# A change to a kernel

A Trainium2 kernel in raw Bass. Each change is traced through the code before it is run; then its result is given, and at the end why.

## The inputs

From the reference program:

~~~python
kernel_name = 'mk_adj_preln_d2_adj_512_3db684'
~~~

The reference program's inputs, by name, type and shape:

~~~text
x: float32 [4096, 512]
adj: float32 [4096, 4096]
L0_gnn_W: float32 [8, 512, 64]
L0_gnn_a_origin: float32 [8, 64]
L0_gnn_a_dst: float32 [8, 64]
L1_gnn_Wks: float32 [8, 512, 64]
L1_gnn_Wqs: float32 [8, 512, 64]
L1_gnn_Wvs: float32 [8, 512, 64]
L1_gnn_Wo: float32 [8, 64, 512]
~~~

## The kernel

This version passes the check below. Parts that the changes do not touch are left out, as marked.

~~~python
import concourse.bass as bass
from concourse import mybir
from contextlib import ExitStack
F32 = mybir.dt.float32
BF16 = mybir.dt.bfloat16
FP16 = mybir.dt.float16
FP8 = mybir.dt.float8e4
U8 = mybir.dt.uint8
U16 = mybir.dt.uint16
ALU = mybir.AluOpType
ACT = mybir.ActivationFunctionType
AX = mybir.AxisListType
RMAX = bass.bass_isa.ReduceOp.max
P = 128
N = 4096
D = 512
H = 8
HD = D // H
NT = N // P
FC = D // P
PAIRS = H // 2
BLK = 512
NB = N // BLK
TB = BLK // P
CH = 4
KC = NT // CH
CW = N // CH
EPS = 1e-5
HEADROOM0 = 60.0
NARROW = 9.0
MX_TOP = 32768.0
E_TOP = 16384.0
HEADROOM1 = 60.0
W_TOP = 64.0
EDGE = 2.0
EDGE_BYTE = 64
AB = 3
HALVES = 2
SB = 3
PB = 4
OB = 2
OWN = (5, 9, 11, 15, 17, 19, 25, 29, 31)
SHARED = [k for k in range(N // P) if k not in OWN]
BLOCKED = -2.0 ** 120
KB = 1024
def graph_layers(nc, x, adj, w0, a_dst, wk, wq, wv, wo, out):
    ctx = ExitStack()
    with ctx:
        def sb(name, shape, dt):
            return ctx.enter_context(nc.sbuf_tensor(name, shape, dt))
        def sem(name):
            return ctx.enter_context(nc.semaphore(name))
        adjt_dram = nc.dram_tensor("adjt_dram", [NT, P, N], U8, kind="Internal").ap()
        x1_dram = nc.dram_tensor("x1_dram", [N, D], F32, kind="Internal").ap()
        w_dram = nc.dram_tensor("w_dram", [4, P, 2 * FC * D], FP16, kind="Internal").ap()
        q_dram = nc.dram_tensor("q_dram", [NB, PAIRS, P, 2 * BLK], FP16, kind="Internal").ap()
# ... lines 57 to 59 left out
        def part(region, at, nbytes, dt):
            return region[:, at // 4:(at + nbytes) // 4].bitcast(dt)
# ... lines 62 to 95 left out
        mask = part(wide, 64 * KB, 16 * KB, U8).rearrange("p (t g n w) -> p t g n w", t=TB, g=NT // 2, w=2)
# ... lines 97 to 134 left out
        bank = [ctx.enter_context(nc.psum_tensor(f"bank{i}", [P, BLK], F32)) for i in range(6, 8)]
        score = [ctx.enter_context(nc.psum_tensor(f"score{i}", [P, 2, BLK], F32)) for i in range(SB)]
        bank = [sc[:, e, :] for sc in score for e in range(2)] + [b[:, :] for b in bank]
        AHEAD = 2
        EARLY = NT - TB
# ... lines 140 to 175 left out
        mask_in = [sem(f"mask_in{c}") for c in range(CH)]
        s_ready, s_exp, p_masked, pv_done, den_done = (sem(n) for n in ("s_ready", "s_exp", "p_masked", "pv_done", "den_done"))
        divided, ot_high = sem("divided"), sem("ot_high")
        pool_added, sums_joined = sem("pool_added"), sem("sums_joined")
# ... lines 180 to 182 left out
        last_divided, last_high, last_low = sem("last_divided"), sem("last_high"), sem("last_low")
        out_stored = [sem(f"out_stored{b}") for b in range(2)]
        CONSTS = 8 + len(OWN)
        PRODUCTS = [(a, b, c) for c in range(FC) for a, b in ((0, 0), (0, 1), (1, 0))]
        STEPS = PAIRS * NT
        POOL_ADDS = len(SHARED) - 1
        def shared_place(k):
            return k // NT * len(SHARED) + SHARED.index(k % NT)
        def own_place(k):
            return k // NT * len(OWN) + OWN.index(k % NT)
        def shared_tile(place):
            return place // len(SHARED) * NT + SHARED[place % len(SHARED)]
        def own_tile(place):
            return place // len(OWN) * NT + OWN[place % len(OWN)]
        assert len(SHARED) * PAIRS % PB == 0 and len(OWN) * PAIRS % OB == 0 and all(k % 2 for k in OWN)
        LEAD = 4
        JOIN, SUM_UP, INVERT, DIVIDE, HIGH, LOW = 1, 3, (6, 8, 10, 13), 14, 16, 17
        after = {20: 0, 22: 1, 26: 2, 28: 3}
        ring = []
        for k in range(STEPS):
            ring.append(("scores", k))
            if k in after:
                ring.append(("output", after[k]))
        TOGETHER = 2
        assert len(ring) % SB == 0 and len(ring) % TOGETHER == 0
        assert all(at % TOGETHER == 1 for at, (kind, k) in enumerate(ring) if kind == "scores" and k % NT in OWN)
        def projected(g, idx, s):
            if idx < PAIRS:
                return keys[:, s, idx, bass.ds(g * BLK, BLK)]
            return qst[:, idx - PAIRS, s, :]
        x_rows = x.rearrange("(a p b) d -> a b p d", p=P, b=2)
        adj_rows = adj.rearrange("(a p b) n -> a b p n", p=P, b=2)
        out_rows = out.rearrange("(a p b) d -> a b p d", p=P, b=2)
        GROUPS = [(0, 1), (1, 2), (2, TB)] + [(t, t + TB) for t in range(TB, NT, TB)]
        PACK_AT = {(NB - 4 + i // 3, 1 + i % 3): i for i in range(3 * CH - 1)}
        TURN_AT = {(NB - 3, 0): (0, 0), (NB - 3, 3): (0, 1), (NB - 2, 2): (1, 0), (NB - 1, 0): (1, 1), (NB - 1, 3): (2, 0)}
        def settled(engine):
            engine.sem_inc(waits_passed, 1)
        block = ctx.enter_context(nc.Block())
        @block.sync
        def _(sp):
            for r in range(PAIRS):
                sp.sem_inc(q_out[r], 16)
            for g in range(NB):
                sp.dma_start(nodes[:, g * TB:(g + 1) * TB, :].rearrange("p (a b) d -> p a b d", b=2),
                             x[g * BLK:(g + 1) * BLK, :].rearrange("(a p b) d -> p a b d", p=P, b=2)).then_inc(x_in[min(g, 2 * AHEAD)], 16)
                if g == 0:
                    for c in range(FC):
                        sp.dma_start(w0_sb[:, c, :].rearrange("p (h d) -> p h d", h=H),
                                     w0[:, c * P:(c + 1) * P, :].rearrange("h p d -> p h d")).then_inc(w0_in, 16)
                    sp.dma_start(adst, a_dst.rearrange("(o h) d -> o (h d)", o=1).broadcast_to([P, D])).then_inc(adst_in, 16)
            for m, w in enumerate((wq, wk, wv, wo)):
                for c in range(FC):
# ... lines 236 to 240 left out
            def load_adj(n, c):
                sp.wait_ge(c_cast, CH * n + c + 1)
                sp.dma_start(adjf[:, c, :], adj_rows[n // 2, n % 2, :, c * CW:(c + 1) * CW]).then_inc(adj_in[c], 16)
            def load_x(t):
                if t == 1:
                    sp.wait_ge(b_val, len(GROUPS))
                    sp.wait_ge(e_hi, 1)
                    sp.wait_ge(e_low, 1)
                sp.wait_ge(c_x1, t + 1)
                sp.dma_start(xt[:, t % 2, :], x_rows[t // 2, t % 2, :, :]).then_inc(xt_in[t % 2], 16)
            def store_adjt(n):
                sp.wait_ge(looped, n + 1)
                sp.dma_start(adjt_dram[n, :, :], turned_bytes[:, n % AB, :]).then_inc(adjt_out[n % AB], 16)
            def store_x1(t):
                sp.wait_ge(c_x1, 2 + t + 1)
                sp.dma_start(x1_dram[t * P:(t + 1) * P, :], nodes[:, t, :]).then_inc(x1_out if t < EARLY else x1_last_out, 16)
            for c in range(CH):
                load_adj(0, c)
            def store_split(m):
                sp.wait_ge(w_lo, m + 1)
                sp.dma_start(w_dram[m, :, :], wsplit[:, m, :, :].rearrange("p s n -> p (s n)")).then_inc(w_out, 16)
# ... lines 262 to 272 left out
            def load_split(dst, m, s):
                sp.dma_start(dst.rearrange("p s c n -> p (s c n)"), w_dram[m, :, :]).then_inc(s, 16)
            def load_projections():
                sp.wait_ge(w_out, 16 * 4)
                sp.wait_ge(c_cast, CH + CH * NT)
                load_split(wq_sb, 0, wq_in)
                load_split(wk_sb, 1, wk_in)
                for b in range(AB):
                    for h in range(HALVES):
                        sp.wait_ge(turned_in[b][h], 16 * ((NT - 1 - b) // AB + 1))
                load_split(wv_sb, 2, wv_in)
# ... lines 284 to 297 left out
            def store_q(g, r):
                sp.wait_ge(d_lo, 2 + g * 8 + PAIRS + r + 1)
                settled(sp)
                sp.dma_start(q_dram[bass.ds(g, 1), r, :, :].rearrange("o p n -> (o p) n"),
                             qst[:, r, :, :].rearrange("p s n -> p (s n)")).then_inc(q_out[r], 16)
            def load_q(qb, r):
                sp.wait_ge(s_ready, STEPS * qb + NT * (r + 1))
                settled(sp)
                sp.dma_start(qs[r].rearrange("p s n -> p (s n)"),
                             q_dram[bass.ds(qb, 1), r, :, :].rearrange("o p n -> (o p) n")).then_inc(q_in[r], 16)
            def load_mask(qb, c):
                sp.wait_ge(p_masked, STEPS * qb + STEPS - NT + KC * (c + 1))
                settled(sp)
                sp.dma_start(mask_all[:, :, c * KC:(c + 1) * KC, :].rearrange("p t k n -> p t (k n)"),
                             adjt_dram[bass.ds(qb * TB, TB), :, c * CW:(c + 1) * CW].rearrange("t p n -> p t n")
                             ).then_inc(mask_in[c], 16)
            with sp.Fori(0, NB - 1) as g:
                for r in range(PAIRS):
# ... lines 316 to 328 left out
            def load_block(qb):
                load_q(qb, 0)
                load_q(qb, 1)
                load_q(qb, 2)
                for c in range(CH - 1):
                    load_mask(qb, c)
                load_q(qb, 3)
                load_mask(qb, CH - 1)
            def load_x1(qb, r):
                sp.wait_ge(out_stored[r % 2], 16 * (2 * qb + r // 2 + 1))
                settled(sp)
                sp.dma_start(xo[:, r % 2, :], x1_dram[bass.ds(qb * BLK + r * P, P), :]).then_inc(xo_in[r % 2], 16)
            def store_out(qb, r):
                sp.wait_ge(out_ready, TB * qb + r + 1)
                settled(sp)
                sp.dma_start(out_rows[bass.ds(qb * (TB // 2) + r // 2, 1), r % 2, :, :].rearrange("o p d -> (o p) d"), xo[:, r % 2, :]).then_inc(out_stored[r % 2], 16)
            def finish_block(qb):
                load_x1(qb, 0)
                load_x1(qb, 1)
                store_out(qb, 0)
                load_x1(qb, 2)
                store_out(qb, 1)
                load_x1(qb, 3)
                store_out(qb, 2)
                store_out(qb, 3)
# ... lines 354 to 359 left out
            load_x1(NB - 1, 1)
            sp.wait_ge(pv_done, PB + STEPS * NB)
            for r in range(2, TB):
                row = (NB - 1) * BLK + r * P
# ... lines 364 to 372 left out
        def _(pool):
# ... lines 374 to 380 left out
            for kt in OWN:
                nc.gpsimd.memset(vscale[:, kt:kt + 1], float(EDGE_BYTE)).then_inc(consts_ready, 1)
            for m in (identf, identb):
                nc.gpsimd.affine_select(out=m[:, :], in_=m[:, :], compare_op=ALU.not_equal, fill=1.0, base=0,
# ... lines 385 to 391 left out
            nc.gpsimd.partition_all_reduce(ext_all[:, :], ext[:, :], P, RMAX).then_inc(ext_all_done, 1)
            nc.gpsimd.tensor_tensor(small[:, 58:59], eps_c, eps_c, ALU.mult).then_inc(pool_back, 1)
            pool.sem_inc(d_sq, 4)
            with pool.Fori(0, NB) as g:
                for idx in range(8):
                    pool.wait_ge(d_hi, g * 8 + idx + 1)
                    pool.wait_ge(d_nrm, g * 8 + idx + 1)
                    high = projected(g, idx, 0)
                    nc.gpsimd.tensor_tensor(sq[:, idx % 2, :], high, high, ALU.mult).then_inc(d_sq, 1)
            pool.sem_inc(pool_added, POOL_ADDS)
            for qb in range(NB):
                for r in range(PAIRS):
                    pair = PAIRS * qb + r
                    for n in range(1, len(SHARED)):
                        k = r * NT + SHARED[n]
                        pool.wait_ge(p_masked, STEPS * (qb + 1) + k + 1)
                        if n == 1:
                            pool.wait_ge(sums_joined, pair + 1)
                            nc.gpsimd.tensor_tensor(pool_sum, prob[:, (shared_place(k) - 1) % PB, :, :],
                                                    prob[:, shared_place(k) % PB, :, :], ALU.add).then_inc(pool_added, 1)
                        else:
                            pool.wait_ge(pool_added, POOL_ADDS * (pair + 1) + n - 1)
                            nc.gpsimd.tensor_tensor(pool_sum, pool_sum, prob[:, shared_place(k) % PB, :, :], ALU.add).then_inc(pool_added, 1)
        @block.scalar
        def _(act):
            act.wait_ge(consts_ready, CONSTS)
            act.sem_inc(a_mx, 2)
            def std_a(g):
                act.wait_ge(aggr_done, TB * (g + 1))
                settled(act)
                nc.scalar.activation(std[:, bass.ds(g * TB, TB)], mv[:, bass.ds(g * TB, TB), 1], ACT.Sqrt, bias=eps_c).then_inc(std_done, 1)
            def norm_a(g, j):
                t = g * TB + j
                if j == 0:
                    act.wait_ge(nmr_done, g + 1)
                act.wait_ge(a_tr, t + 1)
                nc.scalar.activation(ha[:, j, :], nodes[:, bass.ds(t, 1), :].rearrange("p o d -> p (o d)"), ACT.Relu,
                                     bias=nmr[:, bass.ds(t, 1)], scale=rstd[:, bass.ds(t, 1)]).then_inc(a_h, 1)
# ... lines 430 to 449 left out
            def turn(n, h):
                b = n % AB
                act.wait_ge(c_pack, CH * n + CH // HALVES * (h + 1))
                if n >= AB:
                    act.wait_ge(c_mm, 2 + n - AB + 1)
                    act.wait_ge(adjt_out[b], 16 * (n // AB))
                per = NT // 2 // HALVES
                nc.scalar.dma_start(turned[:, b, h * per:(h + 1) * per, :], packed[:, h, :], transpose=True).then_inc(turned_in[b][h], 16)
# ... lines 458 to 502 left out
            def norm_tile(t, j):
                act.wait_ge(d_tr, t + 1)
                nc.scalar.activation(hd[:, j % 2, :], nodes[:, bass.ds(t, 1), :].rearrange("p o d -> p (o d)"), ACT.Relu,
                                     bias=nmr[:, bass.ds(t, 1)], scale=rstd[:, bass.ds(t, 1)]).then_inc(d_h, 1)
# ... lines 507 to 539 left out
            act.sem_inc(o_copied, 1)
            def copy_attention(qb, r, first=False):
                if r == 0 and not first:
                    act.wait_ge(wo_done, TB * qb)
                act.wait_ge(pv_done, PB + STEPS * qb + (r + 1) * NT)
                nc.scalar.copy(ot[:, r, :], bank[6]).then_inc(o_copied, 1)
            def attention_high(qb, r):
                act.wait_ge(divided, PAIRS * qb + r + 1)
                nc.scalar.copy(ot_pair[:, r, 0, :], bank[7]).then_inc(ot_high, 1)
            def flip(qb, kt):
                act.wait_ge(mask_in[kt // KC], 16 * (qb + 1))
                nc.scalar.activation(mask[:, :, kt // 2, :, kt % 2], mask[:, :, kt // 2, :, kt % 2], ACT.Copy, bias=float(EDGE_BYTE), scale=-1.0).then_inc(flipped, 1)
            def exps(qb, first):
                for at, (kind, k) in enumerate(ring):
                    if kind == "output":
                        continue
                    if k + LEAD in OWN:
                        flip(qb, k + LEAD)
                    act.wait_ge(s_ready, STEPS * (qb + 1) + k + 1)
                    sc = score[at % SB][:, :, :]
                    if k % NT in OWN:
                        place = own_place(k)
                        used = own_tile(place - OB)
                        if place >= OB or not first:
                            act.wait_ge(pv_done, PB + STEPS * qb + used + 1)
                        nc.scalar.activation(own_prob[place % OB], sc, ACT.Exp, bias=neg_shift, scale=alpha).then_inc(own_exp, 1)
                    nc.scalar.activation(sc, sc, ACT.Exp, bias=neg_shift, scale=alpha).then_inc(s_exp, 1)
                    if k % NT == 1 and k > NT:
                        copy_attention(qb, k // NT - 1, first)
                    elif k == 1 and not first:
                        copy_attention(qb - 1, PAIRS - 1)
                    if k % NT == HIGH and k > NT:
                        attention_high(qb, k // NT - 1)
                    elif k == HIGH and not first:
                        attention_high(qb - 1, PAIRS - 1)
            exps(0, True)
            for qb in range(1, NB):
                exps(qb, False)
            act.wait_ge(pv_done, PB + STEPS * NB)
            nc.scalar.copy(last_values, bank[6]).then_inc(o_copied, 1)
            for j in range(TB):
                cols = slice(j * P, (j + 1) * P)
                act.wait_ge(last_divided, j + 1)
                nc.scalar.copy(ot_pair[:, PAIRS - 1, 0, cols], last_values[:, cols]).then_inc(last_high, 1)
        @block.vector
        def _(dve):
# ... lines 586 to 592 left out
            def stats_a(g):
                for j in range(TB):
                    t = g * TB + j
                    nc.vector.bn_stats(stats[:, j, :], nodes[:, bass.ds(t, 1), :].rearrange("p o d -> p (o d)")).then_inc(stats_done, 1)
                for j in range(TB):
                    t = g * TB + j
                    dve.wait_ge(stats_done, t + 1)
                    settled(dve)
                    nc.vector.bn_aggr(mva[:, j, :], stats[:, j, :]).then_inc(mva_done, 1)
                dve.wait_ge(mva_done, TB * (g + 1))
                nc.vector.tensor_copy(mv[:, bass.ds(g * TB, TB), :], mva[:, :, :]).then_inc(aggr_done, TB)
            def factors_a(g):
                cols = bass.ds(g * TB, TB)
                dve.wait_ge(std_done, g + 1)
                settled(dve)
                nc.vector.reciprocal(rstd[:, cols], std[:, cols]).then_inc(rstd_done, 1)
                dve.wait_ge(rstd_done, g + 1)
                settled(dve)
                nc.vector.scalar_tensor_tensor(out=nmr[:, cols], in0=mv[:, cols, 0], scalar=-1.0, in1=rstd[:, cols],
                                               op0=ALU.mult, op1=ALU.mult).then_inc(nmr_done, 1)
            def copy_ha(t, j):
                dve.wait_ge(a_tr, TB + t + 1)
                dve.wait_ge(a_mm, t + 1)
                nc.vector.tensor_copy(hta[:, j % 2, :, :], bank[j % 2].rearrange("p (c n) -> p c n", c=FC)).then_inc(a_ht, 1)
            def logits_a(t, j):
                dve.wait_ge(a_mx, 2 + t + 1)
                nc.vector.tensor_tensor(prod[:, j % 2, :], nodes[:, bass.ds(t, 1), :].rearrange("p o d -> p (o d)"),
                                        adst, ALU.mult).then_inc(a_prod, 1)
                nc.vector.tensor_reduce(mabs[:, bass.ds(t, 1)], nodes[:, bass.ds(t, 1), :].rearrange("p o d -> p (o d)"),
                                        AX.X, ALU.max, apply_absolute_value=True).then_inc(a_mabs, 1)
                dve.wait_ge(a_prod, t + 1)
                nc.vector.tensor_reduce(tall[:, bass.ds(t, 1), :].rearrange("p o h -> p (o h)"),
                                        prod[:, j % 2, :].rearrange("p (h d) -> p h d", h=H), AX.X, ALU.add).then_inc(a_t, 1)
# ... lines 626 to 644 left out
            def edges_of(n, c):
                dve.wait_ge(adj_in[c], 16 * (n + 1))
                if CH * n + c >= 2:
                    dve.wait_ge(c_pack, CH * n + c - 1)
                nc.vector.tensor_scalar(edges[:, c % 2, :], adjf[:, c, :], 0.0, float(EDGE_BYTE), ALU.is_gt, ALU.mult).then_inc(c_cast, 1)
            def pack(n, c):
                h, at = c // (CH // HALVES), c % (CH // HALVES)
                if n and at == 0:
                    dve.wait_ge(turned_in[(n - 1) % AB][h], 16 * ((n - 1) // AB + 1))
                dve.wait_ge(c_cast, CH + CH * n + c + 1)
                pairs = edges[:, c % 2, :].rearrange("p (n w) -> p n w", w=2)
                nc.vector.scalar_tensor_tensor(out=packed[:, h, at * (CW // 2):(at + 1) * (CW // 2)], in0=pairs[:, :, 1], scalar=256.0,
                                               in1=pairs[:, :, 0], op0=ALU.mult, op1=ALU.add).then_inc(c_pack, 1)
            def pack_tile(n):
                for c in range(CH):
                    edges_of(n, c)
                    if c:
                        pack(n, c - 1)
                pack(n, CH - 1)
# ... lines 664 to 688 left out
            def norm_factors(n, a, b):
                dve.wait_ge(std_done, n)
                nc.vector.reciprocal(rstd[:, a:b], std[:, a:b]).then_inc(rstd_done, 1)
                dve.wait_ge(rstd_done, n)
                nc.vector.scalar_tensor_tensor(out=nmr[:, a:b], in0=mv[:, a:b, 0], scalar=-1.0, in1=rstd[:, a:b],
                                               op0=ALU.mult, op1=ALU.mult).then_inc(nmr_done, 1)
# ... lines 695 to 715 left out
            def weigh(g):
                a, b = GROUPS[g]
                v = nodes[:, a:b, :].rearrange("p t (h d) -> p (t h) d", h=H)
                e = expt[:, a:b, :].rearrange("p t (h o) -> p (t h) o", o=1).broadcast_to([P, (b - a) * H, HD])
                nc.vector.scalar_tensor_tensor(out=v, in0=v, scalar=mx_scale, in1=e, op0=ALU.mult, op1=ALU.mult).then_inc(b_val, 1)
            def rest(g, high, out, done):
                a, b = GROUPS[g]
                nc.vector.tensor_tensor(out[:, a:b, :], nodes[:, a:b, :], high[:, a:b, 0, :], ALU.subtract).then_inc(done, 1)
# ... lines 724 to 764 left out
            def set_loops(t):
                dve.wait_ge(c_first, t + 1)
                own = adjt_bytes[:, t % AB, t // 2, :, t % 2]
                nc.vector.tensor_tensor(own, own, loops[:, :], ALU.max).then_inc(looped, 1)
# ... lines 769 to 794 left out
            def copy_ht(g, j, u, two=0):
                t = g * TB + j
                dve.wait_ge(d_tr, 2 + t + 1)
                ht = bank[two + j % 2].rearrange("p (c n) -> p c n", c=FC)
                nc.vector.tensor_copy(htd[:, u, 0, :, j * P:(j + 1) * P], ht).then_inc(d_ht_hi, 1)
                dve.wait_ge(d_ht_hi, t + 1)
                nc.vector.tensor_tensor(htd[:, u, 1, :, j * P:(j + 1) * P], ht, htd[:, u, 0, :, j * P:(j + 1) * P],
                                        ALU.subtract).then_inc(d_ht, 1)
# ... lines 803 to 819 left out
            def norms(g, idx):
                kind = 1 if idx < PAIRS else 0
                dve.wait_ge(d_nrm, 2 + g * 8 + idx + 1)
                nc.vector.tensor_reduce(norm_max[:, bass.ds(g * 8 + kind * PAIRS + idx % PAIRS, 1)],
                                        bank[6 + idx % 2], AX.X, ALU.max).then_inc(d_nmax, 1)
            def project(g, u, last):
                if not last:
                    for j in range(TB):
                        copy_ht(g + 1, j, 1 - u)
                for idx in range(8):
                    dve.wait_ge(d_hi, g * 8 + idx + 1)
                    settled(dve)
                    nc.vector.tensor_tensor(projected(g, idx, 1), bank[4 + idx % 2], projected(g, idx, 0), ALU.subtract).then_inc(d_lo, 1)
                    if idx >= 2:
                        norms(g, idx - 2)
                norms(g, 6)
                norms(g, 7)
# ... lines 837 to 842 left out
            for kind in range(2):
                nc.vector.tensor_reduce(nm2[:, kind:kind + 1],
                                        norm_max.rearrange("p (g k r) -> p k g r", g=NB, k=2)[:, kind, :, :],
                                        AX.XY, ALU.max).then_inc(d_nm2, 1)
            nc.vector.scalar_tensor_tensor(out=alpha, in0=wmax_all[:, 0:1], scalar=1.0 / (HD ** 0.5 * W_TOP * W_TOP),
                                           in1=wmax_all[:, 1:2], op0=ALU.mult, op1=ALU.mult).then_inc(d_alpha, 1)
            dve.wait_ge(d_nm2_turned, 1)
            nc.vector.tensor_reduce(nm2_max, bank[7][0:2, 0:P], AX.X, ALU.max).then_inc(d_nm2_max, 1)
            dve.wait_ge(d_nm2_max, 1)
            nc.vector.tensor_scalar(nm2_two, identf[0:2, 0:2], nm2_max, None, ALU.mult).then_inc(d_nm2_max, 1)
            dve.wait_ge(d_nm2_sent, 1)
            nc.vector.tensor_copy(nm2_all, bank[7][:, P:P + 2]).then_inc(d_nm2_all, 1)
            dve.wait_ge(d_nm2_all, 1)
            nc.vector.tensor_tensor(s_prod, nm2_all[:, 0:1], nm2_all[:, 1:2], ALU.mult).then_inc(d_sprod, 1)
            dve.wait_ge(d_alpha, 1)
            dve.wait_ge(d_root, 1)
            nc.vector.scalar_tensor_tensor(out=neg_shift, in0=s_root, scalar=-1.0, in1=alpha, op0=ALU.mult, op1=ALU.mult).then_inc(d_alpha, 1)
            dve.wait_ge(d_alpha, 2)
            nc.vector.tensor_scalar(neg_shift, neg_shift, HEADROOM1, 0.0, ALU.add, ALU.min).then_inc(d_shift, 1)
            dve.sem_inc(ot_done, 1)
            dve.sem_inc(sums_joined, 1)
            def add_own(qb, k, sc):
                pair = PAIRS * qb + k // NT
                if k % NT == OWN[0]:
                    dve.wait_ge(den_done, pair + 1)
                    nc.vector.tensor_scalar(own_sum, sc, float(EDGE_BYTE), None, ALU.mult).then_inc(p_masked, 1)
                else:
                    dve.wait_ge(p_masked, STEPS * (qb + 1) + own_tile(own_place(k) - 1) + 1)
                    nc.vector.scalar_tensor_tensor(out=own_sum, in0=sc, scalar=float(EDGE_BYTE), in1=own_sum,
                                                   op0=ALU.mult, op1=ALU.add).then_inc(p_masked, 1)
            def join(qb, r):
                dve.wait_ge(p_masked, STEPS * (qb + 1) + NT * r + OWN[-1] + 1)
                dve.wait_ge(pool_added, POOL_ADDS * (PAIRS * qb + r + 2))
                nc.vector.tensor_tensor(own_sum, own_sum, pool_sum, ALU.add).then_inc(sums_joined, 1)
            def invert(qb, r, j):
                if j == 0:
                    dve.wait_ge(den_done, 1 + PAIRS * qb + r + 1)
                part_of = bank[7][:, j * P:(j + 1) * P]
                nc.vector.reciprocal(part_of, part_of).then_inc(rden_done, 1)
            def divide(qb, r):
                dve.wait_ge(rden_done, TB * (PAIRS * qb + r + 1))
                dve.wait_ge(o_copied, 1 + PAIRS * qb + r + 1)
                nc.vector.tensor_tensor(bank[7], ot[:, r, :], bank[7], ALU.mult).then_inc(divided, 1)
            def attention_low(qb, r):
                dve.wait_ge(ot_high, PAIRS * qb + r + 1)
                nc.vector.tensor_tensor(ot_pair[:, r, 1, :], bank[7], ot_pair[:, r, 0, :], ALU.subtract).then_inc(ot_done, 1)
            def add_x1(qb, r, src):
                dve.wait_ge(wo_done, TB * qb + r + 1)
                dve.wait_ge(xo_in[r % 2], 16 * (2 * qb + r // 2 + 1))
                nc.vector.scalar_tensor_tensor(out=xo[:, r % 2, :], in0=src, scalar=out_over, in1=xo[:, r % 2, :],
                                               op0=ALU.mult, op1=ALU.add).then_inc(out_ready, 1)
            def masks(qb, first):
                for at, (kind, k) in enumerate(ring):
                    if kind == "output":
                        if not first:
                            add_x1(qb - 1, k, score[at % SB][:, 0, :])
                        continue
                    r, kt = k // NT, k % NT
                    if r == 0 and kt % KC == 0:
                        dve.wait_ge(mask_in[kt // KC], 16 * (qb + 1))
                    dve.wait_ge(s_exp, STEPS * qb + k + 1)
                    if kt in OWN:
                        add_own(qb, k, score[at % SB][:, :, :])
                    else:
                        place = shared_place(k)
                        used = shared_tile(place - PB)
                        if place >= PB or not first:
                            dve.wait_ge(pv_done, PB + STEPS * qb + used + 1)
                        dve.wait_ge(pool_added, POOL_ADDS * (PAIRS * qb + used // NT + 1) + max(SHARED.index(used % NT), 1))
                        nc.vector.tensor_tensor(prob[:, place % PB, :, :].rearrange("p h (t n) -> p h t n", t=TB),
                                                score[at % SB][:, :, :].rearrange("p h (t n) -> p h t n", t=TB),
                                                mask[:, :, kt // 2, :, kt % 2].unsqueeze(1).broadcast_to([P, 2, TB, P]), ALU.mult).then_inc(p_masked, 1)
                    if r or not first:
                        done = (qb, r - 1) if r else (qb - 1, PAIRS - 1)
                        if kt == JOIN:
                            join(*done)
                        if kt in INVERT:
                            invert(*done, INVERT.index(kt))
# ... lines 921 to 927 left out
            def divide_last(j):
                cols = slice(j * P, (j + 1) * P)
                dve.wait_ge(rden_done, TB * (PAIRS * NB - 1) + j + 1)
                dve.wait_ge(o_copied, 1 + PAIRS * NB)
                nc.vector.tensor_tensor(last_values[:, cols], last_values[:, cols], bank[7][:, cols], ALU.mult).then_inc(last_divided, 1)
            def low_last(j):
                cols = slice(j * P, (j + 1) * P)
                dve.wait_ge(last_high, j + 1)
                nc.vector.tensor_tensor(ot_pair[:, PAIRS - 1, 1, cols], last_values[:, cols], ot_pair[:, PAIRS - 1, 0, cols],
                                        ALU.subtract).then_inc(last_low, 1)
            def add_x1_last(r):
                dve.wait_ge(wo_done, TB * (NB - 1) + r + 1)
                if r < 2:
                    dve.wait_ge(xo_in[r], 16 * (2 * (NB - 1) + 1))
                else:
                    dve.wait_ge(xo_last_in[r - 2], 16)
                rows = xo[:, r, :] if r < 2 else xo_last[:, r - 2, :]
                nc.vector.scalar_tensor_tensor(out=rows, in0=score[r // 2][:, r % 2, :], scalar=out_over, in1=rows,
                                               op0=ALU.mult, op1=ALU.add).then_inc(out_ready, 1)
            for j in range(TB):
                invert(NB - 1, PAIRS - 1, j)
# ... lines 949 to 956 left out
        def _(pe):
# ... lines 958 to 966 left out
            def transpose_a(t, j):
                pe.wait_ge(a_h, t + 1)
                pe.wait_ge(a_ht, t + 1)
                for c in range(FC):
                    last = nc.tensor.transpose(bank[j % 2][:, c * P:(c + 1) * P], ha[:, j % TB, c * P:(c + 1) * P], identf[:, :])
                last.then_inc(a_tr, 1)
            def block_a(g, more):
                for j in range(TB):
                    t = g * TB + j
                    if more or j < 2:
                        transpose_a(t + 2, j + 2)
                    pe.wait_ge(a_ht, 2 + t + 1)
                    pe.wait_ge(a_mx, t + 1)
                    for c in range(FC):
                        last = nc.tensor.matmul(bank[2 + j % 2], hta[:, j % 2, c, :], w0_sb[:, c, :], start=c == 0, stop=c == FC - 1)
                    last.then_inc(a_mm, 1)
# ... lines 983 to 988 left out
            def gather(t, k, first, last_k, emx_parts, e_parts, parts):
                u = t % AB
                w = adjt[:, u, k // 2, :, k % 2]
                for s in range(parts):
                    nc.tensor.matmul(bank[u], w, emx_parts[:, k, s, :], start=first and s == 0, stop=last_k and s == parts - 1)
                return nc.tensor.matmul(bank[AB + u][:, 0:3 * H], w, e_parts[:, k, :, :].rearrange("p s h -> p (s h)"),
                                        start=first, stop=last_k)
            def turned_there(t, h):
                pe.wait_ge(turned_in[t % AB][h], 16 * (t // AB + 1))
# ... lines 998 to 1019 left out
            def transpose_d(g, j, two=0):
                t = g * TB + j
                pe.wait_ge(d_h, t + 1)
                pe.wait_ge(d_ht, t + 1)
                for c in range(FC):
                    last = nc.tensor.transpose(bank[two + j % 2][:, c * P:(c + 1) * P], hd[:, j % 2, c * P:(c + 1) * P], identf[:, :])
                last.then_inc(d_tr, 1)
            UNDER = range(64 // 3, 72 // 3)
            TURN_D = (12, 14, 21, 25)
# ... lines 1029 to 1045 left out
            def attend_all(*how):
                attend_three(*how)
                for t in range(AB, NT):
                    attend(t, *how)
# ... lines 1050 to 1055 left out
            def norm(g, idx):
                pe.wait_ge(d_sq, 4 + g * 8 + idx + 1)
                pe.wait_ge(d_nmax, g * 8 + idx + 1)
                nc.tensor.matmul(bank[6 + idx % 2], headones[:, :], sq[:, idx % 2, :], start=True, stop=True).then_inc(d_nrm, 1)
# ... lines 1060 to 1099 left out
            pe.sem_inc(den_done, 1)
            pe.wait_ge(d_vout, 2 + NT)
            pe.wait_ge(d_lo, 2 + 8 * NB)
            pe.wait_ge(wo_in, 16)
            pe.wait_ge(blocker_ready, 1)
            def scores(qb, k, buf):
                r, kt = k // NT, k % NT
                if kt == 0:
                    pe.wait_ge(q_in[r], 16 * (qb + 1))
                for n, (ks, s) in enumerate(((0, 0), (0, 1), (1, 0))):
                    for e in range(2):
                        rows = slice(e * HD, (e + 1) * HD)
                        last = nc.tensor.matmul(score[buf][:, e, :], keys[rows, ks, r, kt * P:(kt + 1) * P],
                                                qs[r][rows, s, :], start=n == 0, stop=n == 2 and kt not in OWN)
                if kt not in OWN:
                    last.then_inc(s_ready, 1)
            def block_out(qb, k, buf):
                r, kt = k // NT, k % NT
                if r == 0:
                    pe.wait_ge(flipped, len(OWN) * qb + OWN.index(kt) + 1)
                    settled(pe)
                for e in range(2):
                    for f in range(2):
                        cols = slice(f * HD, (f + 1) * HD)
                        last = nc.tensor.matmul(score[buf][cols, e, :], blocker[:, cols], mask_float[:, :, kt // 2, :, kt % 2], start=False, stop=True)
                last.then_inc(s_ready, 1)
            def output(qb, r, buf):
                pe.wait_ge(ot_done, 1 + PAIRS * (qb + 1))
                for n, (os, ws, c) in enumerate(PRODUCTS):
                    last = nc.tensor.matmul(score[buf][:, 0, :], ot_pair[:, c, os, r * P:(r + 1) * P], wo_sb[:, ws, c, :],
                                            start=n == 0, stop=n == len(PRODUCTS) - 1)
                last.then_inc(wo_done, 1)
            def values(qb, k):
                r, kt = k // NT, k % NT
                if kt == 0:
                    pe.wait_ge(o_copied, PAIRS * qb + r + 1)
                if kt in OWN:
                    place = own_place(k)
                    pe.wait_ge(own_exp, len(OWN) * PAIRS * qb + place + 1)
                    p = own_prob[place % OB]
                else:
                    pe.wait_ge(p_masked, STEPS * (qb + 1) + k + 1)
                    p = prob[:, shared_place(k) % PB, :, :]
                for e in range(2):
                    last = nc.tensor.matmul(bank[6][e * HD:(e + 1) * HD, :],
                                            nodes[:, kt, (2 * r + e) * HD:(2 * r + e + 1) * HD],
                                            p[:, e, :], start=kt == 0, stop=kt == NT - 1)
                last.then_inc(pv_done, 1)
            def denominators(qb, r):
                pe.wait_ge(ot_done, PAIRS * qb + r + 1)
                pe.wait_ge(sums_joined, 1 + PAIRS * qb + r + 1)
                for e in range(2):
                    last = nc.tensor.matmul(bank[7][e * HD:(e + 1) * HD, :], onesf[:, 0:HD], own_sum[:, e, :], start=True, stop=True)
                last.then_inc(den_done, 1)
            def slot_free(qb, first, at):
                before, k = ring[at - SB]
                if before == "scores":
                    if at >= SB or not first:
                        pe.wait_ge(p_masked, STEPS * (qb + 1 if at >= SB else qb) + k + 1)
                elif not first:
                    pe.wait_ge(out_ready, TB * (qb - 1) + k + 1)
            def place(qb, first, at):
                kind, k = ring[at]
                if kind == "scores":
                    scores(qb, k, at % SB)
                elif not first:
                    output(qb - 1, k, at % SB)
            def gather(qb, first, at):
                kind, k = ring[at]
                if kind != "scores" or at < 0 and first:
                    return
                of = qb if at >= 0 else qb - 1
                values(of, k)
                if k % NT == SUM_UP and k > NT:
                    denominators(of, k // NT - 1)
                elif k == SUM_UP and not first:
                    denominators(of - 1, PAIRS - 1)
            def largest_norms():
                pe.wait_ge(d_nm2, 2)
                nc.tensor.transpose(bank[7][0:2, 0:P], nm2, identf[:, :]).then_inc(d_nm2_turned, 1)
                pe.wait_ge(d_nm2_max, 2)
                nc.tensor.matmul(bank[7][:, P:P + 2], onesf[0:2, :], nm2_two, start=True, stop=True).then_inc(d_nm2_sent, 1)
            def attention(qb, first):
                for at in range(0, len(ring), TOGETHER):
                    for a in range(at, at + TOGETHER):
                        slot_free(qb, first, a)
                        place(qb, first, a)
                    if first and at == 0:
                        largest_norms()
                    if ring[at + 1][0] == "scores" and ring[at + 1][1] % NT in OWN:
                        block_out(qb, ring[at + 1][1], (at + 1) % SB)
                    for a in range(at - TOGETHER, at):
                        gather(qb, first, a)
            attention(0, True)
            for qb in range(1, NB):
                attention(qb, False)
            for at in range(-TOGETHER, 0):
                values(NB - 1, ring[at][1])
            def output_last(r, pairs):
                products = [p for p in PRODUCTS if p[2] in pairs]
                for n, (os, ws, c) in enumerate(products):
                    last = nc.tensor.matmul(score[r // 2][:, r % 2, :], ot_pair[:, c, os, r * P:(r + 1) * P], wo_sb[:, ws, c, :],
                                            start=n == 0 and c == 0, stop=n == len(products) - 1 and c == PAIRS - 1)
                return last
            def denominators_last(sums, first):
                for e in range(2):
                    last = nc.tensor.matmul(bank[7][e * HD:(e + 1) * HD, :], onesf[:, 0:HD], sums[:, e, :], start=first, stop=not first)
                return last
            pe.wait_ge(p_masked, STEPS * (NB + 1))
            pe.wait_ge(out_ready, TB * (NB - 1))
            pe.wait_ge(ot_done, PAIRS * NB)
            output_last(0, range(PAIRS - 1))
            denominators_last(own_sum, True)
            output_last(1, range(PAIRS - 1))
            pe.wait_ge(pool_added, POOL_ADDS * (PAIRS * NB + 1))
            denominators_last(pool_sum, False).then_inc(den_done, 1)
            output_last(2, range(PAIRS - 1))
            output_last(3, range(PAIRS - 1))
# ... lines 1218 to 1220 left out
_INS = ["x", "adj", "L0_gnn_W", "L0_gnn_a_dst", "L1_gnn_Wks", "L1_gnn_Wqs", "L1_gnn_Wvs", "L1_gnn_Wo"]
def kernel(x, adj, L0_gnn_W, L0_gnn_a_origin, L0_gnn_a_dst, L1_gnn_Wks, L1_gnn_Wqs, L1_gnn_Wvs, L1_gnn_Wo):
# ... lines 1223 to 1229 left out
    for name in _INS:
        a = _np.ascontiguousarray(given[name])
        arrays[f"in_{name}_dram"] = a
        args.append(nc.dram_tensor(f"in_{name}_dram", a.shape, _mybir.dt.from_np(a.dtype), kind="ExternalInput").ap())
    out = nc.dram_tensor("out_0_dram", (N, D), F32, kind="ExternalOutput").ap()
# ... lines 1235 to 1238 left out
~~~

## The check

Each version is built for the chip and then run in the instruction-level simulator with its race detector on. The run must end, and the outputs must be finite and agree with the reference within bounds. A version can fail by a data race, a semaphore race, a deadlock, NaN or inf, wrong values, a read of memory that it has not written, or a refusal by the build. The simulator fills memory that was never written with NaN and refuses most reads of bytes that still belong to an earlier tile. The race detector takes semaphore waits and drains, with what follows from them, as order. Queue order serves between TensorE's matmuls and transposes, except in the row-tile case below; on another engine it does not order a compute instruction's write after an earlier compute instruction's read, whatever the distance. It also counts as data races, when nothing orders them, two engines on one PSUM bank and 32-partition quadrant, reads included; two matmuls from different row tiles of one tiling mode into one bank and quadrant; and two Pool instructions in which different Q7 cores both read or both write the same 16 partitions, the cores being counted from each operand's start partition. A wait on an engine's compute instruction covers its earlier compute instructions. Most reads of SBUF or PSUM bytes last written under another tensor's name are refused, padding included.

## Change 1, to the kernel above

~~~diff
--- before.py
+++ after.py
@@ -1,6 +1,7 @@
 import concourse.bass as bass
 from concourse import mybir
 from contextlib import ExitStack
+from itertools import combinations
 F32 = mybir.dt.float32
 BF16 = mybir.dt.bfloat16
 FP16 = mybir.dt.float16
@@ -39,7 +40,7 @@
 SB = 3
 PB = 4
 OB = 2
-OWN = (5, 9, 11, 15, 17, 19, 25, 29, 31)
+OWN = (2, 6, 9, 13, 16, 20, 23, 27, 30)
 SHARED = [k for k in range(N // P) if k not in OWN]
 BLOCKED = -2.0 ** 120
 KB = 1024
@@ -186,26 +187,37 @@
         PRODUCTS = [(a, b, c) for c in range(FC) for a, b in ((0, 0), (0, 1), (1, 0))]
         STEPS = PAIRS * NT
         POOL_ADDS = len(SHARED) - 1
-        def shared_place(k):
-            return k // NT * len(SHARED) + SHARED.index(k % NT)
-        def own_place(k):
-            return k // NT * len(OWN) + OWN.index(k % NT)
-        def shared_tile(place):
-            return place // len(SHARED) * NT + SHARED[place % len(SHARED)]
-        def own_tile(place):
-            return place // len(OWN) * NT + OWN[place % len(OWN)]
-        assert len(SHARED) * PAIRS % PB == 0 and len(OWN) * PAIRS % OB == 0 and all(k % 2 for k in OWN)
+        assert len(SHARED) * PAIRS % PB == 0 and len(OWN) * PAIRS % OB == 0
         LEAD = 4
         JOIN, SUM_UP, INVERT, DIVIDE, HIGH, LOW = 1, 3, (6, 8, 10, 13), 14, 16, 17
-        after = {20: 0, 22: 1, 26: 2, 28: 3}
+        after = {20: 0, 23: 1, 26: 2, 29: 3}
         ring = []
         for k in range(STEPS):
             ring.append(("scores", k))
             if k in after:
                 ring.append(("output", after[k]))
-        TOGETHER = 2
+        TOGETHER = 3
         assert len(ring) % SB == 0 and len(ring) % TOGETHER == 0
-        assert all(at % TOGETHER == 1 for at, (kind, k) in enumerate(ring) if kind == "scores" and k % NT in OWN)
+        lasts = [k for at, (kind, k) in enumerate(ring) if kind == "scores" and at % TOGETHER == TOGETHER - 1]
+        order = []
+        for r in range(PAIRS):
+            taken = min(combinations([k for k in lasts if k // NT == r], len(OWN)),
+                        key=lambda c: (max(abs(k - r * NT - kt) for k, kt in zip(c, OWN)), sum(abs(k - r * NT - kt) for k, kt in zip(c, OWN))))
+            own_tiles, shared_tiles = list(OWN), list(SHARED)
+            order += [own_tiles.pop(0) if k in taken else shared_tiles.pop(0) for k in range(r * NT, (r + 1) * NT)]
+        def tile(k):
+            return order[k]
+        own_steps = [k for k in range(STEPS) if tile(k) in OWN]
+        shared_steps = [k for k in range(STEPS) if tile(k) not in OWN]
+        assert all(tile(k) // KC == k % NT // KC for r in (0, PAIRS - 1) for k in range(r * NT, (r + 1) * NT))
+        def shared_place(k):
+            return shared_steps.index(k)
+        def own_place(k):
+            return own_steps.index(k)
+        def shared_step(place):
+            return place // len(shared_steps) * STEPS + shared_steps[place % len(shared_steps)]
+        def own_step(place):
+            return place // len(own_steps) * STEPS + own_steps[place % len(own_steps)]
         def projected(g, idx, s):
             if idx < PAIRS:
                 return keys[:, s, idx, bass.ds(g * BLK, BLK)]
@@ -403,7 +415,7 @@
                 for r in range(PAIRS):
                     pair = PAIRS * qb + r
                     for n in range(1, len(SHARED)):
-                        k = r * NT + SHARED[n]
+                        k = shared_steps[r * len(SHARED) + n]
                         pool.wait_ge(p_masked, STEPS * (qb + 1) + k + 1)
                         if n == 1:
                             pool.wait_ge(sums_joined, pair + 1)
@@ -553,13 +565,13 @@
                 for at, (kind, k) in enumerate(ring):
                     if kind == "output":
                         continue
-                    if k + LEAD in OWN:
-                        flip(qb, k + LEAD)
+                    if k + LEAD < NT and tile(k + LEAD) in OWN:
+                        flip(qb, tile(k + LEAD))
                     act.wait_ge(s_ready, STEPS * (qb + 1) + k + 1)
                     sc = score[at % SB][:, :, :]
-                    if k % NT in OWN:
+                    if k in own_steps:
                         place = own_place(k)
-                        used = own_tile(place - OB)
+                        used = own_step(place - OB)
                         if place >= OB or not first:
                             act.wait_ge(pv_done, PB + STEPS * qb + used + 1)
                         nc.scalar.activation(own_prob[place % OB], sc, ACT.Exp, bias=neg_shift, scale=alpha).then_inc(own_exp, 1)
@@ -572,8 +584,10 @@
                         attention_high(qb, k // NT - 1)
                     elif k == HIGH and not first:
                         attention_high(qb - 1, PAIRS - 1)
+            flip(0, tile(2))
             exps(0, True)
             for qb in range(1, NB):
+                flip(qb, tile(2))
                 exps(qb, False)
             act.wait_ge(pv_done, PB + STEPS * NB)
             nc.scalar.copy(last_values, bank[6]).then_inc(o_copied, 1)
@@ -863,15 +877,15 @@
             dve.sem_inc(sums_joined, 1)
             def add_own(qb, k, sc):
                 pair = PAIRS * qb + k // NT
-                if k % NT == OWN[0]:
+                if own_place(k) % len(OWN) == 0:
                     dve.wait_ge(den_done, pair + 1)
                     nc.vector.tensor_scalar(own_sum, sc, float(EDGE_BYTE), None, ALU.mult).then_inc(p_masked, 1)
                 else:
-                    dve.wait_ge(p_masked, STEPS * (qb + 1) + own_tile(own_place(k) - 1) + 1)
+                    dve.wait_ge(p_masked, STEPS * (qb + 1) + own_step(own_place(k) - 1) + 1)
                     nc.vector.scalar_tensor_tensor(out=own_sum, in0=sc, scalar=float(EDGE_BYTE), in1=own_sum,
                                                    op0=ALU.mult, op1=ALU.add).then_inc(p_masked, 1)
             def join(qb, r):
-                dve.wait_ge(p_masked, STEPS * (qb + 1) + NT * r + OWN[-1] + 1)
+                dve.wait_ge(p_masked, STEPS * (qb + 1) + own_steps[(r + 1) * len(OWN) - 1] + 1)
                 dve.wait_ge(pool_added, POOL_ADDS * (PAIRS * qb + r + 2))
                 nc.vector.tensor_tensor(own_sum, own_sum, pool_sum, ALU.add).then_inc(sums_joined, 1)
             def invert(qb, r, j):
@@ -901,17 +915,17 @@
                     if r == 0 and kt % KC == 0:
                         dve.wait_ge(mask_in[kt // KC], 16 * (qb + 1))
                     dve.wait_ge(s_exp, STEPS * qb + k + 1)
-                    if kt in OWN:
+                    if k in own_steps:
                         add_own(qb, k, score[at % SB][:, :, :])
                     else:
                         place = shared_place(k)
-                        used = shared_tile(place - PB)
+                        used = shared_step(place - PB)
                         if place >= PB or not first:
                             dve.wait_ge(pv_done, PB + STEPS * qb + used + 1)
-                        dve.wait_ge(pool_added, POOL_ADDS * (PAIRS * qb + used // NT + 1) + max(SHARED.index(used % NT), 1))
+                        dve.wait_ge(pool_added, POOL_ADDS * (PAIRS * qb + used // NT + 1) + max(shared_place(used % STEPS) % len(SHARED), 1))
                         nc.vector.tensor_tensor(prob[:, place % PB, :, :].rearrange("p h (t n) -> p h t n", t=TB),
                                                 score[at % SB][:, :, :].rearrange("p h (t n) -> p h t n", t=TB),
-                                                mask[:, :, kt // 2, :, kt % 2].unsqueeze(1).broadcast_to([P, 2, TB, P]), ALU.mult).then_inc(p_masked, 1)
+                                                mask[:, :, tile(k) // 2, :, tile(k) % 2].unsqueeze(1).broadcast_to([P, 2, TB, P]), ALU.mult).then_inc(p_masked, 1)
                     if r or not first:
                         done = (qb, r - 1) if r else (qb - 1, PAIRS - 1)
                         if kt == JOIN:
@@ -1103,8 +1117,8 @@
             pe.wait_ge(wo_in, 16)
             pe.wait_ge(blocker_ready, 1)
             def scores(qb, k, buf):
-                r, kt = k // NT, k % NT
-                if kt == 0:
+                r, kt = k // NT, tile(k)
+                if k % NT == 0:
                     pe.wait_ge(q_in[r], 16 * (qb + 1))
                 for n, (ks, s) in enumerate(((0, 0), (0, 1), (1, 0))):
                     for e in range(2):
@@ -1114,7 +1128,7 @@
                 if kt not in OWN:
                     last.then_inc(s_ready, 1)
             def block_out(qb, k, buf):
-                r, kt = k // NT, k % NT
+                r, kt = k // NT, tile(k)
                 if r == 0:
                     pe.wait_ge(flipped, len(OWN) * qb + OWN.index(kt) + 1)
                     settled(pe)
@@ -1130,8 +1144,8 @@
                                             start=n == 0, stop=n == len(PRODUCTS) - 1)
                 last.then_inc(wo_done, 1)
             def values(qb, k):
-                r, kt = k // NT, k % NT
-                if kt == 0:
+                r, kt = k // NT, tile(k)
+                if k % NT == 0:
                     pe.wait_ge(o_copied, PAIRS * qb + r + 1)
                 if kt in OWN:
                     place = own_place(k)
@@ -1143,7 +1157,7 @@
                 for e in range(2):
                     last = nc.tensor.matmul(bank[6][e * HD:(e + 1) * HD, :],
                                             nodes[:, kt, (2 * r + e) * HD:(2 * r + e + 1) * HD],
-                                            p[:, e, :], start=kt == 0, stop=kt == NT - 1)
+                                            p[:, e, :], start=k % NT == 0, stop=k % NT == NT - 1)
                 last.then_inc(pv_done, 1)
             def denominators(qb, r):
                 pe.wait_ge(ot_done, PAIRS * qb + r + 1)
@@ -1186,15 +1200,16 @@
                         place(qb, first, a)
                     if first and at == 0:
                         largest_norms()
-                    if ring[at + 1][0] == "scores" and ring[at + 1][1] % NT in OWN:
-                        block_out(qb, ring[at + 1][1], (at + 1) % SB)
+                    kind, k = ring[at + TOGETHER - 1]
+                    if kind == "scores" and k in own_steps:
+                        block_out(qb, k, (at + TOGETHER - 1) % SB)
                     for a in range(at - TOGETHER, at):
                         gather(qb, first, a)
             attention(0, True)
             for qb in range(1, NB):
                 attention(qb, False)
             for at in range(-TOGETHER, 0):
-                values(NB - 1, ring[at][1])
+                gather(NB, False, at)
             def output_last(r, pairs):
                 products = [p for p in PRODUCTS if p[2] in pairs]
                 for n, (os, ws, c) in enumerate(products):
~~~

### Trace

1. The hunks, in order.
 - Import of `combinations`.
 - `OWN` becomes (2, 6, 9, 13, 16, 20, 23, 27, 30), still 9 tiles; SHARED keeps 23, POOL_ADDS stays 22.
 - The ring: outputs after steps 20, 23, 26, 29; `TOGETHER` = 3; a step-to-tile table `order`; `own_step`/`shared_step` replace the tile helpers; the odd-tile assertion goes.
 - Pool: k comes from `shared_steps`.
 - ACT: flips follow `tile(k + LEAD)`, and `flip(qb, tile(2))` precedes each block (semaphores mask_in, flipped).
 - DVE: `add_own`, `join`, `masks` use steps (p_masked, den_done, pool_added, own_sum, prob).
 - PE: `scores`, `block_out`, `values` use `tile(k)`; block_out goes on the third entry of a group; the tail calls `gather(NB, False, at)`.
 - JOIN = 1 and SUM_UP = 3 are not altered.

2. Ring positions. Steps 0..20 sit at 0..20, output 0 at 21, steps 21..23 at 22..24, output 1 at 25, steps 24..26 at 26..28, output 2 at 29, steps 27..29 at 30..32, output 3 at 33, and from step 30 on at = k + 4. Length is 132, divisible by 3 and by SB = 3. Both ring assertions hold.

3. The table. For r = 0, `lasts` holds 2, 5, 8, 11, 14, 17, 20, 22, 24, 29, 31. The smallest largest distance is 2, giving own steps 2, 5, 8, 14, 17, 20, 22, 29, 31. For r ≥ 1, a last place needs (k + 4) % 3 == 2, so k % 3 == 1.
 - r = 1: relative places 2, 5, 8, 11, 14, 17, 20, 23, 26, 29; chosen 2, 5, 8, 14, 17, 20, 23, 26, 29 (distance at most 1).
 - r = 2: chosen 3, 6, 9, 12, 15, 21, 24, 27, 30.
 - r = 3: chosen 1, 7, 10, 13, 16, 19, 22, 28, 31.
 The chunk assertion for r = 0 and 3: step 8 takes tile 9, step 9 tile 8, step 16 tile 17, step 17 tile 16, step 22 tile 23, step 23 tile 22; in r = 3 relative 7 takes tile 6 and relative 23 tile 22. Every tile stays in its chunk of 8, so the build gets past it.

4. Does the first group find its flip? PE's block_out for step 2 waits `flipped` ≥ 9·qb + 1. ACT issues `flip(qb, tile(2))` before any exp of that block, and the remaining flips come at k = 1, 4, 10, 13, 16, 18, 25, 27: nine in all, in OWN order. The count agrees.

5. Prob slots. Four shared steps back is always at least one group back, and `gather` of group G-1 is issued before place of group G+1, which is the first to need group G masked. Negative places: shared_step(-4) = -128 + 122 = -6, with used // NT = -1 and index 88 % 23 = 19, so the pool_added wait names pair 3 of the previous block. No hang from this ring.

6. own_sum. Its first write in a pair now falls on the first own step. `if own_place(k) % len(OWN) == 0:` then `dve.wait_ge(den_done, pair + 1)`. For pair 0, step 2, the wait is den_done ≥ 1, met by `pe.sem_inc(den_done, 1)`. For pair 1 the first own step is k = 34 (own_place 9), so DVE waits den_done ≥ 2. That needs `denominators(0, 0)`.

7. When does PE issue `denominators(0, 0)`? In `gather`: `if k % NT == SUM_UP and k > NT`, that is k = 35, ring position 39. Position 39 is in group 39..41, and `for a in range(at - TOGETHER, at): gather(...)` reaches it only in the iteration at = 42, after 42..44 have been placed.

8. Can PE get there? In the iteration at = 39 it runs slot_free for 39, 40 and 41. For 41, `ring[at - SB]` is ring[38] = ("scores", 34), so it waits p_masked ≥ 128 + 34 + 1 = 163. The 163rd count comes from DVE's add_own at k = 34: DVE issues one p_masked increment per step in order, and step 34's is that of the `tensor_scalar` behind the den_done wait. The circle is therefore:
 - DVE at step 34 waits for den_done 2.
 - den_done 2 comes from PE's gather of step 35.
 - PE must first pass slot_free(41), which waits for p_masked 163 from DVE's step 34.
 Neither wait has another source in the printed lines; `invert` waiting den_done ≥ 1 + pair + 1 confirms one base count plus one per pair.

9. Could the earlier pair's count already be higher? In block 0, r = 0, `k > NT` is false and `first` is true, so no denominators call runs before step 35. den_done is 1 when DVE reaches step 34. The old table had its first own step at 37, two steps after SUM_UP, with two-entry groups: position 39 was gathered in the iteration at = 40, while step 37's slot (41) was not asked for until position 44. The new placement removes that distance.

10. The same place in r = 3 closes a second circle inside DVE: the first own step is relative 1, k = 97, and `masks` calls add_own before `if kt == JOIN: join(*done)`. add_own waits den_done ≥ 4, which needs sums_joined from the join standing behind it on the same in-order queue. In r = 2 the first own step is relative 3 (k = 67, position 71, group 69..71). SUM_UP's step 67 is gathered in iteration 72 only after slot_free(74), which waits for step 67's mask: another circle.

11. Remaining places. The tail `gather(NB, False, -3..-1)` calls `values(NB, k)`, whose thresholds use STEPS·(NB + 1) + k + 1, beyond what is ever counted: `of = qb if at >= 0 else qb - 1` turns NB into NB - 1, so this closes. Values' start and stop follow step order, and step 31 of each pair stops the group correctly. Part of `masks` is left out, but it stands after the add_own call and cannot release the wait ahead of it.

12. Weighing. Nothing stops the build's assertions, and no earlier race appears in the printed lines. The circle at step 34 of block 0 is independent of timing: DVE holds on den_done, PE on p_masked, and ACT, Pool and SP run dry behind them. The forecast is a deadlock in the first query block, in the second head pair.

Verdict before the run: it deadlocks (chance of passing: 3 in 100).

### Result

The version deadlocked.

~~~text
DeadlockException: Deadlock detected!
simulate(): machine quiescent with 26 timeline(s) still parked — deadlock:
  core 0 I-1012: parked on SemWait { wait: SyncWait { sync_type: semaphore, id: 225, ant_name: Some("p_masked"), wait_mode: sem_ge_imm, wait_value: Some(164), wait_reg: None }, receive_overhead_ns: 8 }
  core 0 I-22963: parked on SemWait { wait: SyncWait { sync_type: semaphore, id: 225, ant_name: Some("p_masked"), wait_mode: sem_ge_imm, wait_value: Some(163), wait_reg: None }, receive_overhead_ns: 29 }
  core 0 I-4051: parked on SemWait { wait: SyncWait { sync_type: semaphore, id: 223, ant_name: Some("s_ready"), wait_mode: sem_ge_imm, wait_value: Some(166), wait_reg: None }, receive_overhead_ns: 4 }
  core 0 I-669: parked on SemWait { wait: SyncWait { sync_type: semaphore, id: 223, ant_name: Some("s_ready"), wait_mode: sem_ge_reg, wait_value: None, wait_reg: Some("SP_tmp_666") }, receive_overhead_ns: 0 }
[cut]
~~~

## Trying a fix

Steps 8 and 10 found it. `p_masked` 163 is `slot_free(41)` waiting for step 34's mask; 164 is Pool's add of step 35; `s_ready` 166 is ACT's exp of step 37. The list is cut. `join` and `denominators` must precede every pair's first own mask.

~~~diff
--- before.py
+++ after.py
@@ -190,5 +190,5 @@
         assert len(SHARED) * PAIRS % PB == 0 and len(OWN) * PAIRS % OB == 0
         LEAD = 4
-        JOIN, SUM_UP, INVERT, DIVIDE, HIGH, LOW = 1, 3, (6, 8, 10, 13), 14, 16, 17
+        JOIN, SUM_UP, INVERT, DIVIDE, HIGH, LOW = 0, 1, (6, 8, 10, 13), 14, 16, 17
         after = {20: 0, 23: 1, 26: 2, 29: 3}
         ring = []
@@ -1185,8 +1185,12 @@
                 of = qb if at >= 0 else qb - 1
                 values(of, k)
+            def sum_up(qb, first, at):
+                kind, k = ring[at]
+                if kind != "scores":
+                    return
                 if k % NT == SUM_UP and k > NT:
-                    denominators(of, k // NT - 1)
+                    denominators(qb, k // NT - 1)
                 elif k == SUM_UP and not first:
-                    denominators(of - 1, PAIRS - 1)
+                    denominators(qb - 1, PAIRS - 1)
             def largest_norms():
                 pe.wait_ge(d_nm2, 2)
@@ -1196,4 +1200,6 @@
             def attention(qb, first):
                 for at in range(0, len(ring), TOGETHER):
+                    for a in range(at - TOGETHER, at):
+                        sum_up(qb, first, a)
                     for a in range(at, at + TOGETHER):
                         slot_free(qb, first, a)
~~~

`join` now follows relative step 0, ahead of the earliest own step, relative 1 in r = 3. PE issues the denominators before `slot_free` asks for that own mask: iterations 3, 39, 72 and 102. Their waits need only masks of groups already placed and Pool's finished adds. Counts per pair and the semaphores guarding `own_sum` and bank 7 are unchanged. The remaining risk is a second fault in later blocks or left-out lines. Chance of passing: 80 in 100.

The patched version passed the check.

The run confirms that both circles, and the one for relative step 3, are gone, and that tail and later flips hold; no chip ran it. It cures the fault and keeps the table, but `join` now waits for Pool's last adds one step earlier on DVE's queue, and PE waits for the joined sum before it places the next group's scores. Choosing later first own steps from `lasts` is another place to mend it. The words "every pair's" are too wide: the first pair of the first query block has no predecessor, while the first pair of each later block has one. The sentence with "need only masks" is incomplete: `denominators` also waits for `ot_done`, whose increments for the last blocks stand partly in left-out lines. No hunk was tested alone.

## Why change 1 failed

The rule comes from the code: `own_sum` may be overwritten only after `denominators` has read it, so on PE's in-order queue that call must come before the first `slot_free` wait that needs the overwriting mask, and on DVE's queue the `join` that the call waits for must come before that mask. Before the change the first own step, relative 5, left that distance. A chip would hang too, since the Trainium skill's page on debugging hangs names unsatisfiable waits as a cause; not run.

The trace in hindsight. The forecast was right, and by the real cause. Steps 6 to 8 decided it. The circles of step 10 (k = 67 and k = 97) also hold on recounting. They were never reached in the failing run; the patched version keeps those own steps and passes, because `join` and `denominators` now come first. One false phrase: step 11, "calls `values(NB, k)`"; with `at` below 0, `of` is NB - 1, as the same step then says. The base count of 128 in `p_masked` stands in left-out lines; the trace took it from the thresholds, and the printed 163 agrees. The failing run left the tail call and the flips of later blocks unproved; the patched version ran through both.

To carry over. When steps are reordered or issue groups widened on an in-order PE queue, recount for each head pair whether the call that raises a semaphore is issued before the slot wait that depends on its consumer. Check also the first step that overwrites a shared sum against the join and the matmul that read it.
